# Deeper software pipeline for the opening layernorm: a seven-tile input ring over the probs and pt buffers, four-deep statistics scalars, and rescheduled first projections

A Trainium2 kernel in raw Bass, reviewed for correctness before it was run.

## The reference

~~~python
import numpy as np
import jax
import jax.numpy as jnp
def _softmax(x, axis=-1):
    return jax.nn.softmax(x, axis=axis)
def _gelu(x):
    return jax.nn.gelu(x, approximate=True)
def _silu(x):
    return jax.nn.silu(x)
def _sigmoid(x):
    return jax.nn.sigmoid(x)
def _layernorm(x, axis=-1, eps=1e-05):
    m = jnp.mean(x, axis=axis, keepdims=True)
    v = jnp.var(x, axis=axis, keepdims=True)
    return (x - m) / jnp.sqrt(v + eps)
def _scatter_add(tgt, idx, src, axis=0):
    return tgt.at[idx].add(src)
def _segment_sum(src, seg, n):
    return jax.ops.segment_sum(src, seg, n)
kernel_name = 'mk_sandwich_d1_jaxref_r2_2c6d74'
def setup_inputs(seed: int=0):
    np.random.seed(seed)
    _w = jnp.asarray
    def _L0_attn_setup():
        import jax, jax.numpy as jnp
        import numpy as np
        NUM_HEADS = 16
        key = jax.random.key(seed)
        ks = jax.random.split(key, 9)
        B, S, D = (2, 1024, 1024)
        scale = 1.0 / np.sqrt(D).astype(np.float32)
        x = jax.random.normal(ks[0], (B, S, D), jnp.float32)
        wq = jax.random.normal(ks[1], (D, D), jnp.float32) * scale
        wk = jax.random.normal(ks[2], (D, D), jnp.float32) * scale
        wv = jax.random.normal(ks[3], (D, D), jnp.float32) * scale
        wo = jax.random.normal(ks[4], (D, D), jnp.float32) * scale
        bq = jax.random.normal(ks[5], (D,), jnp.float32) * 0.02
        bk = jax.random.normal(ks[6], (D,), jnp.float32) * 0.02
        bv = jax.random.normal(ks[7], (D,), jnp.float32) * 0.02
        bo = jax.random.normal(ks[8], (D,), jnp.float32) * 0.02
        return {'x': x, 'wq': wq, 'bq': bq, 'wk': wk, 'bk': bk, 'wv': wv, 'bv': bv, 'wo': wo, 'bo': bo}
    _L0_attn_in = _L0_attn_setup()
    def _L0_ffn_setup():
        import jax, jax.numpy as jnp
        import numpy as np
        B, T, D = (4, 512, 1024)
        N, S, H = (8, 8, 8)
        ETA = 1.0
        key = jax.random.key(seed)
        ks = jax.random.split(key, 9)
        return {'x': jax.random.normal(ks[0], (B, T, D), jnp.float32), 'select_weight': jax.random.normal(ks[1], (N, D, S), jnp.float32) / D, 'select_mean_diff': jax.random.normal(ks[2], (N, D), jnp.float32) / D, 'imp_center': jax.random.normal(ks[3], (N,), jnp.float32), 'imp_slope': jax.random.normal(ks[4], (N,), jnp.float32) * 5.0, 'lora_update': jax.random.normal(ks[5], (N, D, H), jnp.float32) * 0.02, 'lora_degen': jax.random.normal(ks[6], (N, D, H), jnp.float32) * 0.02, 'bias_w': jax.random.normal(ks[7], (N, D), jnp.float32) * 0.02, 'debias_w': jax.random.normal(ks[8], (N, D), jnp.float32) * 0.02}
    _L0_ffn_in = _L0_ffn_setup()
    _d = {'L0_attn_x': _L0_attn_in['x'], 'L0_attn_wq': _L0_attn_in['wq'], 'L0_attn_bq': _L0_attn_in['bq'], 'L0_attn_wk': _L0_attn_in['wk'], 'L0_attn_bk': _L0_attn_in['bk'], 'L0_attn_wv': _L0_attn_in['wv'], 'L0_attn_bv': _L0_attn_in['bv'], 'L0_attn_wo': _L0_attn_in['wo'], 'L0_attn_bo': _L0_attn_in['bo'], 'L0_ffn_select_weight': _L0_ffn_in['select_weight'], 'L0_ffn_select_mean_diff': _L0_ffn_in['select_mean_diff'], 'L0_ffn_imp_center': _L0_ffn_in['imp_center'], 'L0_ffn_imp_slope': _L0_ffn_in['imp_slope'], 'L0_ffn_lora_update': _L0_ffn_in['lora_update'], 'L0_ffn_lora_degen': _L0_ffn_in['lora_degen'], 'L0_ffn_bias_w': _L0_ffn_in['bias_w'], 'L0_ffn_debias_w': _L0_ffn_in['debias_w']}
    _x0 = _d['L0_attn_x']
    _d['L0_attn_x'] = jax.random.normal(jax.random.fold_in(jax.random.key(seed), 1), (2, 2048, 1024), dtype=_x0.dtype)
    del _x0
    return _d
def reference(L0_attn_x, L0_attn_wq, L0_attn_bq, L0_attn_wk, L0_attn_bk, L0_attn_wv, L0_attn_bv, L0_attn_wo, L0_attn_bo, L0_ffn_select_weight, L0_ffn_select_mean_diff, L0_ffn_imp_center, L0_ffn_imp_slope, L0_ffn_lora_update, L0_ffn_lora_degen, L0_ffn_bias_w, L0_ffn_debias_w):
    def _L0_attn_ref(x, wq, bq, wk, bk, wv, bv, wo, bo):
        import jax, jax.numpy as jnp
        import numpy as np
        NUM_HEADS = 16
        B, S, D = x.shape
        H = NUM_HEADS
        hd = D // H
        inv_sqrt_hd = jnp.float32(1.0 / np.sqrt(hd))
        q = (x @ wq.T + bq).reshape(B, S, H, hd)
        k = (x @ wk.T + bk).reshape(B, S, H, hd)
        v = (x @ wv.T + bv).reshape(B, S, H, hd)
        scores = jnp.einsum('bqhd,bkhd->bhqk', q, k) * inv_sqrt_hd
        causal = jnp.triu(jnp.ones((S, S), dtype=bool), k=1)
        scores = jnp.where(causal[None, None, :, :], -jnp.inf, scores)
        probs = jax.nn.softmax(scores, axis=-1)
        attn = jnp.einsum('bhqk,bkhd->bqhd', probs, v).reshape(B, S, D)
        return attn @ wo.T + bo
    def _L0_ffn_ref(x, select_weight, select_mean_diff, imp_center, imp_slope, lora_update, lora_degen, bias_w, debias_w):
        import jax, jax.numpy as jnp
        import numpy as np
        B, T, D = (4, 512, 1024)
        N, S, H = (8, 8, 8)
        ETA = 1.0
        x_diff = x[:, None, :, :] - select_mean_diff[None, :, None, :]
        x_diff = x_diff / jnp.linalg.norm(x_diff, axis=3, keepdims=True)
        cont = jnp.einsum('nds,bntd->bnts', select_weight, x_diff) ** 2
        score = cont.sum(axis=-1)
        gate = jax.nn.sigmoid(imp_slope[None, :, None] * (score - imp_center[None, :, None]))
        sel_scale = gate.max(axis=1)[..., None]
        sel_idx = gate.argmax(axis=1)
        debias = jnp.take(debias_w, sel_idx, axis=0)
        bias = jnp.take(bias_w, sel_idx, axis=0)
        upd = jnp.take(lora_update, sel_idx, axis=0)
        dgn = jnp.take(lora_degen, sel_idx, axis=0)
        x_debias = x - debias
        mod_x = jnp.einsum('btdh,btd->bth', upd, x_debias)
        degen_up = jnp.einsum('btdh,bth->btd', dgn, mod_x)
        mod_x_bias = ETA * (bias + degen_up)
        return (1.0 - sel_scale) * x + sel_scale * mod_x_bias
    x = L0_attn_x
    x = x + _layernorm(_L0_attn_ref(_layernorm(x, axis=-1), L0_attn_wq, L0_attn_bq, L0_attn_wk, L0_attn_bk, L0_attn_wv, L0_attn_bv, L0_attn_wo, L0_attn_bo), axis=-1)
    x = x + _layernorm(_L0_ffn_ref(_layernorm(x, axis=-1), L0_ffn_select_weight, L0_ffn_select_mean_diff, L0_ffn_imp_center, L0_ffn_imp_slope, L0_ffn_lora_update, L0_ffn_lora_degen, L0_ffn_bias_w, L0_ffn_debias_w), axis=-1)
    return x
_drawn_inputs = setup_inputs
def setup_inputs(seed=0):
    import zlib
    import numpy as np
    out = dict(_drawn_inputs(seed))
    spreads = {}
    factors = {'L0_attn_bq': 4.513, 'L0_attn_bk': 8.0, 'L0_ffn_debias_w': 5.239}
    for name, (base, spread) in spreads.items():
        noise = np.random.default_rng([zlib.crc32(name.encode()), seed]).standard_normal(out[name].shape)
        drawn = base * np.exp(spread * noise) if base else spread * noise
        out[name] = jnp.asarray(drawn.astype(out[name].dtype))
    for name, factor in factors.items():
        out[name] = (out[name] * factor).astype(out[name].dtype)
    return out
~~~

## The kernel before

This version passed the check below.

Parts that the change does not touch are left out, as marked.

~~~python
import math
from contextlib import ExitStack
import concourse.bass as bass
from concourse import mybir
ALU = mybir.AluOpType
ACT = mybir.ActivationFunctionType
F32 = mybir.dt.float32
F16 = mybir.dt.float16
BF16 = mybir.dt.bfloat16
AX_X = mybir.AxisListType.X
P = 128
B, S, D, H = 2, 2048, 1024, 16
HD = D // H
BH = B * H
KT = D // P
EPS = 1e-5
QT = S // P
N_EXP, N_SEL, N_LOW = 8, 8, 8
FF = N_EXP * N_SEL + N_EXP * N_LOW + N_EXP
LOWS = N_EXP * N_LOW
BIAS_HI, BIAS_LO = LOWS, LOWS + 32
X_SCALE, W_SCALE, QKV_SCALE, P_SCALE = 2.0 ** 4, 2.0 ** 8, 2.0 ** 3, 2.0 ** 8
LOG_P_SCALE = math.log(P_SCALE)
PROJ_UNSCALE = QKV_SCALE / (X_SCALE * W_SCALE)
SOFTMAX_SCALE = HD ** -0.5 / QKV_SCALE ** 2
OUT_UNSCALE = 1.0 / (QKV_SCALE * W_SCALE)
FFN_SCALE = 2.0 ** 12
DOTS_UNSCALE = 1.0 / (X_SCALE * FFN_SCALE)
PAIRS = BH // 2
HALF_PAIRS = PAIRS // B
HEADS = (slice(0, HD), slice(HD, P))
W_COLS = KT * P + P
CHUNK = 8
STEPS = []
# ... lines 35 to 37 left out
NSTEP = len(STEPS)
PER_ROUND = 3
N_ROUND = NSTEP // PER_ROUND
NTASK = 2 * NSTEP
LAG = 3
S_RING, P_RING, HL_RING, PT_RING = 3, 3, 6, 4
N_UNIT = 12
UNITS = {"start": [(m, c) for c in range(4) for m in "kqv"],
# ... lines 46 to 51 left out
KIND = {PAIRS - 1: "last", HALF_PAIRS - 2: "pre", HALF_PAIRS - 1: "turn"}
order_of = lambda p: UNITS["start" if p == 0 else KIND.get(p - 1, "mid")]
WHICH = {"q": 0, "k": 1, "v": 2}
ATOMS = {"q": KT, "k": KT, "v": 4 * KT}
STEPS_PER_UNIT = NSTEP // N_UNIT
last_step = lambda kind, m: STEPS_PER_UNIT * (1 + max(u for u, (n, c) in enumerate(UNITS[kind]) if n == m)) - 1
SPLITS = {kind: {1: "q", last_step(kind, "k") + 1: "k", last_step(kind, "v") + 1: "v"} for kind in ("mid", "pre", "turn")}
SPLITS["last"] = {}
LN_TILES = S // P
NORM_STEPS = [{3 * p + i: 5 + 7 * i for i in range(3)} for p in range(5)] + [{15: 5}] + [{}] * (PAIRS - 6)
TURN_CHUNKS = [0, 1, 3, 2]
TURN_TILES = [4 * c + i for c in TURN_CHUNKS for i in range(4)]
TURN_STEPS = {"pre": {8 + 2 * i: i for i in range(8)}, "turn": {2 * i: 8 + i for i in range(8)}}
START_AT = [4 * (u // 3) + 6 + u % 3 for u in range(N_UNIT)]
FIRST_LATE = min(u for u in range(N_UNIT) if START_AT[u] >= LN_TILES)
def units_ending(kind, i):
    return [i // STEPS_PER_UNIT] if UNITS[kind] and i >= 0 and i % STEPS_PER_UNIT == STEPS_PER_UNIT - 1 else []
def attend_phase(nc, x, w_pairs, unit_in, mask_in, xn_scratch, o_scratch, arena, fin):
    with ExitStack() as ctx:
        sb = lambda name, shape, dt: ctx.enter_context(nc.sbuf_tensor(name, shape, dt))
        psum = lambda name: ctx.enter_context(nc.psum_tensor(name, [P, 512], F32))
        sem = lambda name: ctx.enter_context(nc.semaphore(name))
# ... lines 74 to 93 left out
        o_hl = sb("o_hl", [P, 2, 2, 4, 2 * HD], F16)
        unit_rows = sb("unit_rows", [P, 2, P], BF16)
        mask = sb("mask", [P, 2, P], BF16)
        x_in = sb("x_in", [P, D], F32)
        xn = sb("xn", [P, 2 * D], F16)
        stats = sb("stats_a", [P, 2, 6], F32)
        moments = sb("moments_a", [P, 2], F32)
        var_eps = sb("var_eps_a", [P, 1], F32)
        rstd = sb("rstd_a", [P, 1], F32)
        eps = sb("eps_a", [P, 1], F32)
        minus_half = sb("minus_half_a", [P, 1], F32)
        s_ps = [ctx.enter_context(nc.psum_tensor(f"s_ps{i}", [P, CHUNK * P], F32)) for i in range(S_RING)]
        o_ps, u_ps = psum("o_ps"), psum("u_ps")
        o_acc = o_ps[:, 0:6 * (HD + 1)].rearrange("p (a h f) -> p a h f", a=3, h=2)
        consts_loaded = sem("consts_loaded_a")
        set_done = sem("set_done_a")
        pool_set = sem("pool_set")
        zeros_set = sem("zeros_set")
        xn_stored = sem("xn_stored")
        x_loaded = [sem(f"x_loaded{i}") for i in range(P_RING + 1)]
        stats_done = sem("stats_done_a")
        moments_done = sem("moments_done_a")
        var_done = sem("var_done_a")
        rstd_done = sem("rstd_done_a")
        x_norm_done = sem("x_norm_done")
        xn_hi_done = sem("xn_hi_done")
# ... lines 120 to 176 left out
        def bank_of(p, u):
            return s_ps[S_RING - 1][:, 0:512] if p == 0 and u % 2 else u_ps[:]
        def dst_of(p, m, c, part):
            if m == "v":
                return v[p % 2][:, 4 * c:4 * c + 4, part, :, 0:HD]
            return nat[p % 2][:, 2 * WHICH[m] + part, c * 512:(c + 1) * 512]
        def shaped(m, tile):
            return tile[:].rearrange("p (t h f) -> p t h f", t=4, h=2) if m == "v" else tile[:]
        block = ctx.enter_context(nc.Block())
        @block.sync
        def _(sp):
            def load_x(tile, sem_, b, t):
                sp.dma_start(tile[:], x_view[b, t]).then_inc(sem_, 16)
            def transpose_x(n, i, source):
                tok = i * P
                sp.dma_start_transpose(xt.rearrange("p l k n -> p (l k) n")[:, :, tok:tok + P], source).then_inc(
                    xt_done[n % 4], 16)
            def load_weight(p, m):
                if weight_at(p, m) > 1:
                    sp.wait_ge(w_lo_done, weight_at(p, m) - 1)
                sp.dma_start(w_raw[:], w_pairs[p % HALF_PAIRS, WHICH[m]]).then_inc(w_loaded, 16)
            def transpose_probs(p, i):
                nb = STEPS[i][2]
                for h in range(2):
                    n = NTASK * p + 2 * i + h
                    if n >= PT_RING:
                        sp.wait_ge(pv_done, n - PT_RING + 1)
                    sp.wait_ge(p_lo_done, n + 1)
                    sp.dma_start_transpose(pt[n % PT_RING][:, 0:2 * nb, :], hl[n % HL_RING][:, 0:2 * nb * P]).then_inc(
                        pt_done[n % PT_RING], 16)
            def store_rows(p, half):
# ... lines 208 to 214 left out
            def body(p, kind):
                for i in range(NSTEP):
                    n = TURN_STEPS.get(kind, {}).get(i)
                    if n is not None:
                        tile = TURN_TILES[n]
                        sp.wait_ge(xn_stored, 16 * LN_TILES)
                        sp.wait_ge(unit_done, units_before(HALF_PAIRS - 1, [(m, tile // 4) for m in "qkv"]))
                        transpose_x(LN_TILES + n, tile, xn_scratch[tile])
                    step = step_of(p, i, kind)
                    if step:
                        transpose_probs(*step)
                    for tile, at in NORM_STEPS[p].items():
                        if i == at - 3:
                            if tile >= 1:
                                sp.wait_ge(xn_lo_done, LN_TILES + tile)
                            load_x(x_in, x_loaded[P_RING], 1, tile)
                        if i == at + 2:
                            sp.wait_ge(xn_lo_done, LN_TILES + tile + 1)
                            sp.dma_start(xn_scratch[tile], xn[:]).then_inc(xn_stored, 16)
                    split = next_split(p, kind, i - 1)
                    if split:
                        target, m = split
# ... lines 237 to 243 left out
                    if kind == "last" and i == 0:
                        sp.wait_ge(unit_done, N_UNIT * PAIRS)
                        sp.wait_ge(s_done, NTASK * (PAIRS - 1))
                        sp.wait_ge(mix_set, 2)
# ... lines 248 to 250 left out
                            sp.dma_start(tile, source).then_inc(fin_loaded, 16)
                    if kind == "last" and i >= 4 and i < KT:
                        sp.wait_ge(wo_lo_done, i - 3)
                        sp.dma_start(wo_raw[i % 4], fin["w_view"][i]).then_inc(wo_loaded[i % 4], 16)
                if kind == "last":
                    store_rows(p, 1)
            for i in range(P_RING):
                load_x(probs[i], x_loaded[i], 0, i)
            load_weight(0, "k")
            sp.dma_start(fin["ident"][:], fin["ident_in"]).then_inc(consts_loaded, 16)
            sp.dma_start(unit_rows[:], unit_in).then_inc(consts_loaded, 16)
            sp.dma_start(mask[:], mask_in).then_inc(consts_loaded, 16)
            for i in range(LN_TILES):
                sp.wait_ge(xn_lo_done, i + 1)
                transpose_x(i, i, hl[i % 4][:])
                if i + P_RING < LN_TILES:
                    load_x(probs[i % P_RING], x_loaded[i % P_RING], 0, i + P_RING)
                if i < 2:
                    load_weight(0, "vq"[i])
                if i == 3:
                    load_weight(1, "k")
            load_weight(1, "v")
            load_weight(1, "q")
# ... lines 274 to 278 left out
        def _(pe):
# ... lines 280 to 302 left out
            def times_v(p, i, h):
# ... lines 304 to 306 left out
                if h == 0:
                    pe.wait_ge(unit_lo_done, units_before(p, [("v", c) for c in range((k0 + nb + 3) // 4)]))
                pe.wait_ge(pt_done[n % PT_RING], 16 * (n // PT_RING + 1))
                if first and done >= 1:
                    pe.wait_ge(part_done, done)
# ... lines 312 to 362 left out
            pe.wait_ge(set_done, 2)
            pe.wait_ge(full_done, N_UNIT)
            for i in range(LAG):
                scores(0, i)
            pairs(body)
        @block.vector
        def _(dve):
# ... lines 370 to 374 left out
            def norm_stats(i, tile, loaded, n):
                dve.wait_ge(loaded, 16 * (n + 1))
                for h in range(2):
                    last = nc.vector.bn_stats(stats[:, h, :], tile[:, h * 512:(h + 1) * 512])
                last.then_inc(stats_done, 1)
                dve.wait_ge(stats_done, i + 1)
                if i >= 1:
                    dve.wait_ge(rstd_done, i)
                    dve.wait_ge(x_norm_done, i)
                nc.vector.bn_aggr(moments[:], stats[:].rearrange("p h e -> p (h e)")).then_inc(moments_done, 1)
            def norm_apply(i, tile):
                dve.wait_ge(rstd_done, i + 1)
                nc.vector.tensor_scalar(tile[:], tile[:], moments[:, 0:1], rstd[:], ALU.subtract, ALU.mult).then_inc(
                    x_norm_done, 1)
            def xn_low(i, tile, out):
                dve.wait_ge(xn_hi_done, i + 1)
                nc.vector.scalar_tensor_tensor(out[:, D:2 * D], tile[:], X_SCALE, out[:, 0:D], ALU.mult,
                                               ALU.subtract).then_inc(xn_lo_done, 1)
            def split_weight(p, m):
                dve.wait_ge(w_hi_done, weight_at(p, m))
                if m == "v":
                    nc.vector.tensor_scalar(bv_row[:], w_raw[:, KT * P:W_COLS], QKV_SCALE, None, ALU.mult)
                else:
                    nc.vector.tensor_scalar(bias_cols[:, WHICH[m]:WHICH[m] + 1], w_raw[:, KT * P:KT * P + 1], QKV_SCALE,
                                            None, ALU.mult)
                nc.vector.scalar_tensor_tensor(w[:, WHICH[m], 1, :], w_raw[:, 0:KT * P], W_SCALE, w[:, WHICH[m], 0, :],
                                               ALU.mult, ALU.subtract).then_inc(w_lo_done, 1)
            def unit_full(p, u):
                m, c = order_of(p)[u]
                bank = bank_of(p, u)
                dve.wait_ge(unit_done, N_UNIT * p + u + 1)
                dve.wait_ge(w_lo_done, weight_at(p, m))
                if N_UNIT * p + u >= 2:
                    dve.wait_ge(unit_lo_done, N_UNIT * p + u - 1)
                if m == "v":
                    nc.vector.scalar_tensor_tensor(full[u % 2][:].rearrange("p (t f) -> p t f", t=4),
                                                   bank.rearrange("p (t f) -> p t f", t=4), PROJ_UNSCALE,
                                                   bv_row[:].unsqueeze(1).broadcast_to([P, 4, P]), ALU.mult,
                                                   ALU.add).then_inc(full_done, 1)
                else:
                    nc.vector.tensor_scalar(full[u % 2][:], bank, PROJ_UNSCALE,
                                            bias_cols[:, WHICH[m]:WHICH[m] + 1], ALU.mult, ALU.add).then_inc(full_done, 1)
            def row_max(p, i):
                r, (t, k0, nb, acc) = i // PER_ROUND, STEPS[i]
                for h in range(2):
# ... lines 420 to 424 left out
                    nc.vector.tensor_scalar(exp_bias[:, r, acc, h:h + 1], neg_max[:, r, acc, h:h + 1], SOFTMAX_SCALE,
                                            LOG_P_SCALE, ALU.mult, ALU.add).then_inc(bias_done, 1)
            def row_min(p, r):
                n = N_ROUND * p + r
# ... lines 429 to 448 left out
            def output_sum(p, r):
                n = N_ROUND * p + r
                dve.wait_ge(part_done, n + 1)
                if n >= 1:
                    dve.wait_ge(long_done, n)
                nc.vector.tensor_reduce(o_long[:], o_part[:].rearrange("p c h f -> p h f c"), AX_X, ALU.add).then_inc(
                    sum_done, 1)
                dve.wait_ge(sum_done, n + 1)
                nc.vector.reciprocal(inv_long[:], o_long[:, :, HD]).then_inc(inv_long_done, 1)
            def center_wo(k):
                raw = wo_raw[k % 4]
                dve.wait_ge(wo_loaded[k % 4], 16 * (k // 4 + 1))
                for h in range(2):
                    last = nc.vector.bn_stats(stats[:, h, :], raw[:, h * 512:(h + 1) * 512])
                last.then_inc(wo_stats, 1)
                dve.wait_ge(wo_stats, k + 1)
                nc.vector.bn_aggr(moments[:], stats[:].rearrange("p h e -> p (h e)")).then_inc(wo_moments, 1)
                dve.wait_ge(wo_moments, k + 1)
                nc.vector.tensor_scalar(raw, raw, moments[:, 0:1], W_SCALE, ALU.subtract, ALU.mult).then_inc(wo_centered, 1)
            def wo_low(k):
                dve.wait_ge(wo_hi_done, k + 1)
                nc.vector.tensor_tensor(fin["w_lo"][:, k, :], wo_raw[k % 4], fin["w_hi"][:, k, :], ALU.subtract).then_inc(
                    wo_lo_done, 1)
            def center_rows(n, row):
                for h in range(2):
                    last = nc.vector.bn_stats(stats[:, h, :], row[:, h * 512:(h + 1) * 512])
                last.then_inc(fin_stats, 1)
                dve.wait_ge(fin_stats, n + 1)
                nc.vector.bn_aggr(moments[:], stats[:].rearrange("p h e -> p (h e)")).then_inc(fin_moments, 1)
                dve.wait_ge(fin_moments, n + 1)
                nc.vector.tensor_scalar(row, row, moments[:, 0:1], None, ALU.subtract).then_inc(fin_centered, 1)
            def split_ffn_weights():
                low, bias_hi, bias_lo = slice(0, LOWS), slice(BIAS_HI, BIAS_HI + N_EXP), slice(BIAS_LO, BIAS_LO + N_EXP)
                dve.wait_ge(fin_centered, 3)
                for to, raw, rows, scale in (("ffn_hi", "ffn_w", slice(0, P), FFN_SCALE),
                                             ("mix_w1", "degen", slice(0, P), W_SCALE),
                                             ("mix_w2", "bias", bias_hi, W_SCALE), ("bias_hi", "bias", bias_lo, W_SCALE)):
                    nc.vector.tensor_scalar(fin[to][rows], fin[raw][rows], scale, None, ALU.mult).then_inc(
                        ffn_hi_done, 1)
                dve.wait_ge(ffn_hi_done, 4)
# ... lines 489 to 493 left out
            def body(p, kind):
                for i in range(NSTEP):
# ... lines 496 to 507 left out
                    if split:
                        split_weight(*split)
                    if i % PER_ROUND == 0:
                        row_min(p, i // PER_ROUND)
                    for tile, at in NORM_STEPS[p].items():
                        if i == at:
                            norm_stats(LN_TILES + tile, x_in, x_loaded[P_RING], tile)
                        if i == at + 1:
                            norm_apply(LN_TILES + tile, x_in)
                        if i == at + 2:
                            xn_low(LN_TILES + tile, x_in, xn)
                    if kind == "last":
                        if i == 0:
                            dve.wait_ge(unit_done, N_UNIT * PAIRS)
                            nc.vector.memset(fin["mix_w2"][:], 0.0).then_inc(mix_set, 1)
                            nc.vector.memset(fin["bias"][:], 0.0).then_inc(mix_set, 1)
                        if 2 <= i < 2 + KT:
# ... lines 525 to 530 left out
                                center_rows(n, fin[row][:])
                        if i == 15:
                            split_ffn_weights()
                if kind == "last":
                    output_read(p, N_ROUND - 1)
                    output_sum(p, N_ROUND - 1)
            norm_stats(0, probs[0], x_loaded[0], 0)
            for i in range(LN_TILES):
                norm_apply(i, probs[i % P_RING])
                if i + 1 < LN_TILES:
                    norm_stats(i + 1, probs[(i + 1) % P_RING], x_loaded[(i + 1) % P_RING], (i + 1) // P_RING)
                xn_low(i, probs[i % P_RING], hl[i % 4])
                if i < 3:
                    split_weight(0, "kvq"[i])
                for u in range(FIRST_LATE):
                    if i == START_AT[u]:
                        unit_full(0, u)
            for u in range(FIRST_LATE, N_UNIT):
                unit_full(0, u)
            split_weight(1, "k")
            for i in range(LAG):
                row_max(0, i)
                if i == 1:
                    split_weight(1, "v")
            pairs(body)
        @block.scalar
        def _(act):
            def xn_high(i, tile, out):
                act.wait_ge(x_norm_done, i + 1)
                nc.scalar.activation(out[:, 0:D], tile[:], ACT.Copy, scale=X_SCALE).then_inc(xn_hi_done, 1)
            def split_weight(p, m):
                act.wait_ge(w_loaded, 16 * weight_at(p, m))
                if p >= 1:
                    act.wait_ge(unit_done, units_before(p - 1, [(m, c) for c in range(4)]))
                nc.scalar.activation(w[:, WHICH[m], 0, :], w_raw[:, 0:KT * P], ACT.Copy, scale=W_SCALE).then_inc(
                    w_hi_done, 1)
            def unit_high(p, u):
                m, c = order_of(p)[u]
                act.wait_ge(full_done, N_UNIT * p + u + 1)
                if m == "v" and p >= 2:
                    act.wait_ge(pv_done, NTASK * (p - 1))
                if m != "v" and p >= 2:
                    act.wait_ge(s_done, NTASK * (p - 1))
                nc.scalar.activation(dst_of(p, m, c, 0), shaped(m, full[u % 2]), ACT.Copy).then_inc(unit_hi_done, 1)
            def exponentials(p, i, h):
                r, (t, k0, nb, acc) = i // PER_ROUND, STEPS[i]
                n = NTASK * p + 2 * i + h
                act.wait_ge(bias_done, n + 1)
                if n >= P_RING:
                    act.wait_ge(p_lo_done, n - P_RING + 1)
                nc.scalar.activation(probs[n % P_RING][:, 0:nb * P], s_ps[n % S_RING][:, 0:nb * P], ACT.Exp,
                                     bias=exp_bias[:, r, acc, h:h + 1], scale=SOFTMAX_SCALE).then_inc(exp_done, 1)
                act.wait_ge(exp_done, n + 1)
                if n >= HL_RING:
                    old = n - HL_RING
                    act.wait_ge(pt_done[old % PT_RING], 16 * (old // PT_RING + 1))
                nc.scalar.activation(hl[n % HL_RING][:, 0:nb * P], probs[n % P_RING][:, 0:nb * P], ACT.Copy).then_inc(
                    p_hi_done, 1)
            def chunk_factors(p, r):
# ... lines 590 to 597 left out
            def rows_high(n):
# ... lines 599 to 602 left out
                nc.scalar.activation(o_hl[:, 0].rearrange("p w t c -> p (w t c)"),
                                     o_rows[:].rearrange("p w t h f -> p (w t h f)"), ACT.Copy).then_inc(o_hi_done, 1)
            def wo_high(k):
                act.wait_ge(wo_centered, k + 1)
                nc.scalar.activation(fin["w_hi"][:, k, :], wo_raw[k % 4], ACT.Copy).then_inc(wo_hi_done, 1)
            def body(p, kind):
                for i in range(NSTEP):
# ... lines 610 to 626 left out
                    if kind == "last" and 2 <= i < 2 + KT:
                        wo_high(i - 2)
                    for tile, at in NORM_STEPS[p].items():
                        if i == at + 1:
                            if tile > 0:
                                act.wait_ge(xn_stored, 16 * tile)
                            xn_high(LN_TILES + tile, x_in, xn)
                if kind == "last":
                    rows_high(2 * p + 1)
            for i in range(LN_TILES):
                if i >= 4:
                    act.wait_ge(xt_done[i % 4], 16 * (i // 4))
                xn_high(i, probs[i % P_RING], hl[i % 4])
                if i < 3:
                    split_weight(0, "kvq"[i])
                for u in range(FIRST_LATE):
                    if i == START_AT[u]:
                        unit_high(0, u)
            for u in range(FIRST_LATE, N_UNIT):
                unit_high(0, u)
            split_weight(1, "k")
            for i in range(4):
                act.wait_ge(xt_done[i], 64)
            act.wait_ge(xn_lo_done, LN_TILES)
            for i in range(LAG):
                for h in range(2):
                    exponentials(0, i, h)
# ... lines 654 to 657 left out
        def _(pool):
            nc.gpsimd.memset(eps[:], EPS).then_inc(pool_set, 1)
            nc.gpsimd.memset(minus_half[:], -0.5).then_inc(pool_set, 1)
            pool.wait_ge(pool_set, 2)
            def norm_scale(i):
                pool.wait_ge(moments_done, i + 1)
                nc.gpsimd.tensor_tensor(var_eps[:], moments[:, 1:2], eps[:], ALU.add).then_inc(var_done, 1)
                pool.wait_ge(var_done, i + 1)
                nc.gpsimd.tensor_tensor(rstd[:], var_eps[:], minus_half[:], ALU.pow).then_inc(rstd_done, 1)
            def probs_low(p, i, h):
                n, w = NTASK * p + 2 * i + h, STEPS[i][2] * P
                pool.wait_ge(p_hi_done, n + 1)
                hi = hl[n % HL_RING][:, 0:w]
                nc.gpsimd.tensor_tensor(hl[n % HL_RING][:, w:2 * w], probs[n % P_RING][:, 0:w], hi,
                                        ALU.subtract).then_inc(p_lo_done, 1)
            def unit_low(p, u):
                m, c = order_of(p)[u]
                pool.wait_ge(unit_hi_done, N_UNIT * p + u + 1)
                nc.gpsimd.tensor_tensor(dst_of(p, m, c, 1), shaped(m, full[u % 2]), dst_of(p, m, c, 0),
                                        ALU.subtract).then_inc(unit_lo_done, 1)
            def long_rows(p, r):
                n = N_ROUND * p + r
                pool.wait_ge(inv_long_done, n + 1)
                if n >= 4:
                    pool.wait_ge(o_lo_done, n // 4)
                nc.gpsimd.tensor_tensor(o_rows[:, 0, STEPS[PER_ROUND * r][0] % 4], o_long[:, :, 0:HD],
                                        inv_long[:].unsqueeze(2).broadcast_to([P, 2, HD]), ALU.mult).then_inc(
                    long_done, 1)
            def rows_low(n):
                pool.wait_ge(o_hi_done, n + 1)
                hi, lo = (o_hl[:, part].rearrange("p w t c -> p (w t c)") for part in range(2))
                nc.gpsimd.tensor_tensor(lo, o_rows[:].rearrange("p w t h f -> p (w t h f)"), hi, ALU.subtract).then_inc(
                    o_lo_done, 1)
            def body(p, kind):
# ... lines 692 to 706 left out
                    for tile, at in NORM_STEPS[p].items():
                        if i == at:
                            norm_scale(LN_TILES + tile)
                if kind == "last":
                    long_rows(p, N_ROUND - 1)
                    rows_low(2 * p + 1)
            for i in range(LN_TILES):
                norm_scale(i)
                for u in range(FIRST_LATE):
                    if i == START_AT[u]:
                        unit_low(0, u)
            for u in range(FIRST_LATE, N_UNIT):
                unit_low(0, u)
            for i in range(LAG):
# ... lines 721 to 723 left out
def finish_inputs(nc, ctx, x, o_scratch, wo, b_o, ident_in, ffn_in, ffn_probe, ffn_mix, own_in, rank_in, center, slope):
    arena = ctx.enter_context(nc.sbuf_tensor("arena", [P, 2 * KT * S], F16))
# ... lines 726 to 734 left out
    fin = dict(
        arena=arena,
        ident=ctx.enter_context(nc.sbuf_tensor("ident_bc", [P, P], F32)),
# ... lines 738 to 767 left out
def finish_phase(nc, fin, out):
    with ExitStack() as ctx:
        sb = lambda name, shape, dt: ctx.enter_context(nc.sbuf_tensor(name, shape, dt))
        psum = lambda name, shape: ctx.enter_context(nc.psum_tensor(name, shape, F32))
        sem = lambda name: ctx.enter_context(nc.semaphore(name))
        ring = lambda n, name, shape, dt: [sb(f"{name}{i}", shape, dt) for i in range(n)]
        NT = B * QT
        HALF = 512
        halves = [slice(0, HALF), slice(HALF, D)]
        SEL, LOW, DIF = slice(0, 64), slice(64, 128), slice(128, 136)
        DIST_SCALE = X_SCALE ** 2 / D
# ... lines 779 to 866 left out
        def _(sp):
            def load_x(m):
                if m >= XIN:
                    sp.wait_ge(x1_done, m - XIN + 1)
                sp.dma_start(x_in[m % XIN][:], x_view[m // QT, m % QT]).then_inc(x_loaded[m % XIN], 16)
            def load_o(m):
                if m >= OT:
# ... lines 874 to 962 left out
        def _(dve):
# ... lines 964 to 967 left out
            def attention_out(m, h):
# ... lines 969 to 972 left out
                nc.vector.scalar_tensor_tensor(attn[m % 2][:, halves[h]], proj_ps[m % 2][h][:], OUT_UNSCALE,
                                               bo_row[:, halves[h]], ALU.mult, ALU.add).then_inc(attn_done, 1)
            def residual(m):
                dve.wait_ge(attn_rstd_done, m + 1)
                dve.wait_ge(x_loaded[m % XIN], 16 * (m // XIN + 1))
                if m >= X1:
                    dve.wait_ge(result_done, m - X1 + 1)
                    dve.wait_ge(x2_done, m - X1 + 1)
                nc.vector.scalar_tensor_tensor(x1[m % X1][:], attn[m % 2][:], attn_rstd[m % SC][:], x_in[m % XIN][:],
                                               ALU.mult, ALU.add).then_inc(x1_done, 1)
            def x1_stats(m):
                dve.wait_ge(x1_done, m + 1)
# ... lines 985 to 988 left out
                if m >= SC:
                    dve.wait_ge(norm2_done, m - SC + 1)
                    dve.wait_ge(shift_done, m - SC + 1)
                nc.vector.bn_aggr(moments[m % SC][:], stats[:].rearrange("p h e -> p (h e)")).then_inc(moments_done, 1)
            GATE_STEPS = 18
            num, dist, inv, score, off, logit, gate1, gate, first, chosen = (select[:, i, :] for i in range(10))
# ... lines 995 to 1000 left out
            def gate_logits(m):
# ... lines 1002 to 1005 left out
                nc.vector.scalar_tensor_tensor(dist, dots_ps[:, DIF], -2.0 * DOTS_UNSCALE * DIST_SCALE, offsets[:, DIF],
                                               ALU.mult, ALU.add).then_inc(dots_read, 1)
                settled()
                dve.wait_ge(dots_read, m + 1)
# ... lines 1010 to 1020 left out
            def gates(m):
# ... lines 1022 to 1052 left out
                assert count[0] == GATE_STEPS * (m + 1), count
                nc.vector.tensor_tensor(mix[:, LOWS:P], low_rank[:], mix[:, 0:LOWS], ALU.subtract).then_inc(mix_done, 1)
            def ffn_out(m):
                dve.wait_ge(mixed_done, 2 * m + 2)
# ... lines 1057 to 1059 left out
                nc.vector.scalar_tensor_tensor(y[m % 2][:], x2[m % X2][:], sel_rest[m % 2][:], mixed[m % 2][:], ALU.mult,
                                               ALU.add).then_inc(y_done, 1)
            def last_residual(m):
                dve.wait_ge(y_rstd_done, m + 1)
                if m >= 2:
                    dve.wait_ge(stored[m % 2], 16 * (m // 2))
                nc.vector.scalar_tensor_tensor(result[m % 2][:], y[m % 2][:], y_rstd[m % SC][:], x1[m % X1][:], ALU.mult,
                                               ALU.add).then_inc(result_done, 1)
            def step(m, has):
                if has(-1):
# ... lines 1070 to 1082 left out
                if m == 1:
                    dve.wait_ge(offsets_ps_done, 1)
                    nc.vector.tensor_copy(offsets[:, 0:128], dots_ps[:, 0:128]).then_inc(offsets_done, 1)
                    nc.vector.tensor_scalar(offsets[:, DIF], dots_ps[:, DIF], DIST_SCALE, None, ALU.mult).then_inc(
                        offsets_done, 1)
                    dve.wait_ge(offsets_done, 2)
# ... lines 1089 to 1093 left out
        def _(act):
# ... lines 1095 to 1101 left out
            def x2_norm(m):
# ... lines 1103 to 1106 left out
                nc.scalar.activation(x2[m % X2][:], x1[m % X1][:], ACT.Identity, bias=shift[m % SC][:],
                                     scale=x1_rstd[m % SC][:]).then_inc(x2_done, 1)
            def x2_high(m):
                act.wait_ge(x2_done, m + 1)
                if m >= 2:
                    act.wait_ge(x2t_loaded[m % 2], 16 * (m // 2))
                nc.scalar.activation(x2_hl[m % 2][:, 0:D], x2[m % X2][:], ACT.Copy).then_inc(x2_hi_done, 1)
            def gate_exp(m):
                act.wait_ge(logit_done, m + 1)
                nc.scalar.activation(select[:, 6, :], select[:, 5, :], ACT.Exp, scale=-1.0).then_inc(gate_exp_done, 1)
            def mix_transposed(m):
                act.wait_ge(mix_ps_done, m + 1)
                if m >= 1:
                    act.wait_ge(ffn_done, 2 * m)
                nc.scalar.activation(mix_t[:], mix_ps[:], ACT.Copy).then_inc(mix_t_done, 1)
            def ffn_gated(m):
                for h in range(2):
# ... lines 1124 to 1126 left out
                    nc.scalar.activation(mixed[m % 2][:, halves[h]], ffn_ps[h][:], ACT.Copy,
                                         scale=sel_out[m % 2][:]).then_inc(mixed_done, 1)
            def y_squares(m):
                act.wait_ge(y_done, m + 1)
# ... lines 1131 to 1149 left out
        @block.gpsimd
        def _(pool):
            nc.gpsimd.memset(minus_half[:], -0.5).then_inc(set_done, 1)
            pool.wait_ge(set_done, 1)
            def zero_mean_rstd(m, total, var, rstd, total_done, var_done, rstd_done, read):
                pool.wait_ge(total_done, m + 1)
                if m >= SC:
                    pool.wait_ge(read, m - SC + 1)
                nc.gpsimd.tensor_scalar(var[m % SC][:], total[m % SC][:], 1.0 / D, EPS, ALU.mult, ALU.add).then_inc(
                    var_done, 1)
                pool.wait_ge(var_done, m + 1)
                nc.gpsimd.tensor_tensor(rstd[m % SC][:], var[m % SC][:], minus_half[:], ALU.pow).then_inc(rstd_done, 1)
            def x2_scale(m):
                at = m % SC
                pool.wait_ge(moments_done, m + 1)
                if m >= SC:
                    pool.wait_ge(x2_done, m - SC + 1)
                    pool.wait_ge(dots_read, m - SC + 1)
                nc.gpsimd.tensor_scalar(neg_mean[at][:], moments[at][:, 0:1], -1.0, None, ALU.mult)
                nc.gpsimd.tensor_scalar(x1_var[at][:], moments[at][:, 1:2], EPS, X_SCALE ** -2, ALU.add, ALU.mult).then_inc(
                    x1_var_done, 1)
                pool.wait_ge(x1_var_done, m + 1)
                nc.gpsimd.tensor_tensor(x1_rstd[at][:], x1_var[at][:], minus_half[:], ALU.pow).then_inc(x1_rstd_done, 1)
                pool.wait_ge(x1_rstd_done, m + 1)
                nc.gpsimd.tensor_tensor(shift[at][:], neg_mean[at][:], x1_rstd[at][:], ALU.mult).then_inc(shift_done, 1)
                nc.gpsimd.tensor_tensor(part2[at][:], moments[at][:, 1:2], x1_rstd[at][:], ALU.mult).then_inc(part2_done, 1)
                pool.wait_ge(part2_done, m + 1)
                nc.gpsimd.tensor_tensor(norm2[at][:], part2[at][:], x1_rstd[at][:], ALU.mult).then_inc(norm2_done, 1)
            def x2_low(m):
                pool.wait_ge(x2_hi_done, m + 1)
                if m >= 2:
                    pool.wait_ge(x2t_loaded[m % 2], 16 * (m // 2))
                nc.gpsimd.tensor_tensor(x2_hl[m % 2][:, D:2 * D], x2[m % X2][:], x2_hl[m % 2][:, 0:D],
                                        ALU.subtract).then_inc(x2_lo_done, 1)
# ... lines 1184 to 1193 left out
def attention_ffn(nc, x, w_pairs, w_o, b_o, ffn_in, ffn_probe, ffn_mix, center, slope, ident, unit_rows, mask, own,
                  rank, out):
    xn_scratch = nc.dram_tensor("xn_scratch", (S // P, P, 2 * D), F16, kind="Internal").ap()
    o_scratch = nc.dram_tensor("o_scratch", (B, QT, P, 2, D), F16, kind="Internal").ap()
# ... lines 1198 to 1201 left out
def kernel(L0_attn_x, L0_attn_wq, L0_attn_bq, L0_attn_wk, L0_attn_bk, L0_attn_wv, L0_attn_bv, L0_attn_wo, L0_attn_bo,
# ... lines 1203 to 1219 left out
    by_half = lambda m: np.tile(m.reshape(2, HD, P).transpose(1, 0, 2), (2, 1, 1)).astype(ml_dtypes.bfloat16)
# ... lines 1221 to 1239 left out
    for name, array in arrays.items():
        array = np.ascontiguousarray(array)
        given[f"in_{name}"] = array
        aps.append(nc.dram_tensor(f"in_{name}", array.shape, mybir.dt.from_np(array.dtype), kind="ExternalInput").ap())
    aps.append(nc.dram_tensor("out", (B * S, D), F32, kind="ExternalOutput").ap())
# ... lines 1245 to 1248 left out
~~~

## The change

The opening layernorm over sixteen row tiles is meant to run with more loads and more statistics in flight. The input ring grows from three tiles to seven by borrowing the four `pt` buffers, idle until attention starts, as float32 views. `moments`, `var_eps` and `rstd` become rings of four, so Vector can compute statistics two tiles ahead while GpSimd computes the reciprocal deviation and Scalar makes the high half. Low halves trail by one tile, the first projection units move two trips later, and the next pair's k weights are split before the last unit.

~~~diff
--- before.py
+++ after.py
@@ -61,9 +61,10 @@
 NORM_STEPS = [{3 * p + i: 5 + 7 * i for i in range(3)} for p in range(5)] + [{15: 5}] + [{}] * (PAIRS - 6)
 TURN_CHUNKS = [0, 1, 3, 2]
 TURN_TILES = [4 * c + i for c in TURN_CHUNKS for i in range(4)]
 TURN_STEPS = {"pre": {8 + 2 * i: i for i in range(8)}, "turn": {2 * i: 8 + i for i in range(8)}}
-START_AT = [4 * (u // 3) + 6 + u % 3 for u in range(N_UNIT)]
+START_AT = [4 * (u // 3) + 8 + u % 3 for u in range(N_UNIT)]
+X_RING = P_RING + PT_RING
 FIRST_LATE = min(u for u in range(N_UNIT) if START_AT[u] >= LN_TILES)
 def units_ending(kind, i):
     return [i // STEPS_PER_UNIT] if UNITS[kind] and i >= 0 and i % STEPS_PER_UNIT == STEPS_PER_UNIT - 1 else []
 def attend_phase(nc, x, w_pairs, unit_in, mask_in, xn_scratch, o_scratch, arena, fin):
@@ -96,11 +97,11 @@
         mask = sb("mask", [P, 2, P], BF16)
         x_in = sb("x_in", [P, D], F32)
         xn = sb("xn", [P, 2 * D], F16)
         stats = sb("stats_a", [P, 2, 6], F32)
-        moments = sb("moments_a", [P, 2], F32)
-        var_eps = sb("var_eps_a", [P, 1], F32)
-        rstd = sb("rstd_a", [P, 1], F32)
+        moments = [sb(f"moments_a{i}", [P, 2], F32) for i in range(4)]
+        var_eps = [sb(f"var_eps_a{i}", [P, 1], F32) for i in range(4)]
+        rstd = [sb(f"rstd_a{i}", [P, 1], F32) for i in range(4)]
         eps = sb("eps_a", [P, 1], F32)
         minus_half = sb("minus_half_a", [P, 1], F32)
         s_ps = [ctx.enter_context(nc.psum_tensor(f"s_ps{i}", [P, CHUNK * P], F32)) for i in range(S_RING)]
         o_ps, u_ps = psum("o_ps"), psum("u_ps")
@@ -109,9 +110,9 @@
         set_done = sem("set_done_a")
         pool_set = sem("pool_set")
         zeros_set = sem("zeros_set")
         xn_stored = sem("xn_stored")
-        x_loaded = [sem(f"x_loaded{i}") for i in range(P_RING + 1)]
+        x_loaded = [sem(f"x_loaded{i}") for i in range(X_RING + 1)]
         stats_done = sem("stats_done_a")
         moments_done = sem("moments_done_a")
         var_done = sem("var_done_a")
         rstd_done = sem("rstd_done_a")
@@ -179,15 +180,16 @@
         def dst_of(p, m, c, part):
             if m == "v":
                 return v[p % 2][:, 4 * c:4 * c + 4, part, :, 0:HD]
             return nat[p % 2][:, 2 * WHICH[m] + part, c * 512:(c + 1) * 512]
+        x_first = [t[:] for t in probs] + [t[:].rearrange("p b n -> p (b n)").bitcast(F32) for t in pt]
         def shaped(m, tile):
             return tile[:].rearrange("p (t h f) -> p t h f", t=4, h=2) if m == "v" else tile[:]
         block = ctx.enter_context(nc.Block())
         @block.sync
         def _(sp):
             def load_x(tile, sem_, b, t):
-                sp.dma_start(tile[:], x_view[b, t]).then_inc(sem_, 16)
+                sp.dma_start(tile, x_view[b, t]).then_inc(sem_, 16)
             def transpose_x(n, i, source):
                 tok = i * P
                 sp.dma_start_transpose(xt.rearrange("p l k n -> p (l k) n")[:, :, tok:tok + P], source).then_inc(
                     xt_done[n % 4], 16)
@@ -226,9 +228,9 @@
                     for tile, at in NORM_STEPS[p].items():
                         if i == at - 3:
                             if tile >= 1:
                                 sp.wait_ge(xn_lo_done, LN_TILES + tile)
-                            load_x(x_in, x_loaded[P_RING], 1, tile)
+                            load_x(x_in[:], x_loaded[X_RING], 1, tile)
                         if i == at + 2:
                             sp.wait_ge(xn_lo_done, LN_TILES + tile + 1)
                             sp.dma_start(xn_scratch[tile], xn[:]).then_inc(xn_stored, 16)
                     split = next_split(p, kind, i - 1)
@@ -253,19 +255,21 @@
                         sp.wait_ge(wo_lo_done, i - 3)
                         sp.dma_start(wo_raw[i % 4], fin["w_view"][i]).then_inc(wo_loaded[i % 4], 16)
                 if kind == "last":
                     store_rows(p, 1)
-            for i in range(P_RING):
-                load_x(probs[i], x_loaded[i], 0, i)
+            load_x(x_first[0], x_loaded[0], 0, 0)
+            load_x(x_first[1], x_loaded[1], 0, 1)
             load_weight(0, "k")
+            for i in range(2, X_RING):
+                load_x(x_first[i], x_loaded[i], 0, i)
             sp.dma_start(fin["ident"][:], fin["ident_in"]).then_inc(consts_loaded, 16)
             sp.dma_start(unit_rows[:], unit_in).then_inc(consts_loaded, 16)
             sp.dma_start(mask[:], mask_in).then_inc(consts_loaded, 16)
             for i in range(LN_TILES):
                 sp.wait_ge(xn_lo_done, i + 1)
                 transpose_x(i, i, hl[i % 4][:])
-                if i + P_RING < LN_TILES:
-                    load_x(probs[i % P_RING], x_loaded[i % P_RING], 0, i + P_RING)
+                if i + X_RING < LN_TILES:
+                    load_x(x_first[i % X_RING], x_loaded[i % X_RING], 0, i + X_RING)
                 if i < 2:
                     load_weight(0, "vq"[i])
                 if i == 3:
                     load_weight(1, "k")
@@ -377,19 +381,19 @@
                 for h in range(2):
                     last = nc.vector.bn_stats(stats[:, h, :], tile[:, h * 512:(h + 1) * 512])
                 last.then_inc(stats_done, 1)
                 dve.wait_ge(stats_done, i + 1)
-                if i >= 1:
-                    dve.wait_ge(rstd_done, i)
-                    dve.wait_ge(x_norm_done, i)
-                nc.vector.bn_aggr(moments[:], stats[:].rearrange("p h e -> p (h e)")).then_inc(moments_done, 1)
+                if i >= 4:
+                    dve.wait_ge(rstd_done, i - 3)
+                    dve.wait_ge(x_norm_done, i - 3)
+                nc.vector.bn_aggr(moments[i % 4][:], stats[:].rearrange("p h e -> p (h e)")).then_inc(moments_done, 1)
             def norm_apply(i, tile):
                 dve.wait_ge(rstd_done, i + 1)
-                nc.vector.tensor_scalar(tile[:], tile[:], moments[:, 0:1], rstd[:], ALU.subtract, ALU.mult).then_inc(
+                nc.vector.tensor_scalar(tile, tile, moments[i % 4][:, 0:1], rstd[i % 4][:], ALU.subtract, ALU.mult).then_inc(
                     x_norm_done, 1)
             def xn_low(i, tile, out):
                 dve.wait_ge(xn_hi_done, i + 1)
-                nc.vector.scalar_tensor_tensor(out[:, D:2 * D], tile[:], X_SCALE, out[:, 0:D], ALU.mult,
+                nc.vector.scalar_tensor_tensor(out[:, D:2 * D], tile, X_SCALE, out[:, 0:D], ALU.mult,
                                                ALU.subtract).then_inc(xn_lo_done, 1)
             def split_weight(p, m):
                 dve.wait_ge(w_hi_done, weight_at(p, m))
                 if m == "v":
@@ -461,11 +465,11 @@
                 for h in range(2):
                     last = nc.vector.bn_stats(stats[:, h, :], raw[:, h * 512:(h + 1) * 512])
                 last.then_inc(wo_stats, 1)
                 dve.wait_ge(wo_stats, k + 1)
-                nc.vector.bn_aggr(moments[:], stats[:].rearrange("p h e -> p (h e)")).then_inc(wo_moments, 1)
+                nc.vector.bn_aggr(moments[0][:], stats[:].rearrange("p h e -> p (h e)")).then_inc(wo_moments, 1)
                 dve.wait_ge(wo_moments, k + 1)
-                nc.vector.tensor_scalar(raw, raw, moments[:, 0:1], W_SCALE, ALU.subtract, ALU.mult).then_inc(wo_centered, 1)
+                nc.vector.tensor_scalar(raw, raw, moments[0][:, 0:1], W_SCALE, ALU.subtract, ALU.mult).then_inc(wo_centered, 1)
             def wo_low(k):
                 dve.wait_ge(wo_hi_done, k + 1)
                 nc.vector.tensor_tensor(fin["w_lo"][:, k, :], wo_raw[k % 4], fin["w_hi"][:, k, :], ALU.subtract).then_inc(
                     wo_lo_done, 1)
@@ -473,11 +477,11 @@
                 for h in range(2):
                     last = nc.vector.bn_stats(stats[:, h, :], row[:, h * 512:(h + 1) * 512])
                 last.then_inc(fin_stats, 1)
                 dve.wait_ge(fin_stats, n + 1)
-                nc.vector.bn_aggr(moments[:], stats[:].rearrange("p h e -> p (h e)")).then_inc(fin_moments, 1)
+                nc.vector.bn_aggr(moments[0][:], stats[:].rearrange("p h e -> p (h e)")).then_inc(fin_moments, 1)
                 dve.wait_ge(fin_moments, n + 1)
-                nc.vector.tensor_scalar(row, row, moments[:, 0:1], None, ALU.subtract).then_inc(fin_centered, 1)
+                nc.vector.tensor_scalar(row, row, moments[0][:, 0:1], None, ALU.subtract).then_inc(fin_centered, 1)
             def split_ffn_weights():
                 low, bias_hi, bias_lo = slice(0, LOWS), slice(BIAS_HI, BIAS_HI + N_EXP), slice(BIAS_LO, BIAS_LO + N_EXP)
                 dve.wait_ge(fin_centered, 3)
                 for to, raw, rows, scale in (("ffn_hi", "ffn_w", slice(0, P), FFN_SCALE),
@@ -510,13 +514,13 @@
                     if i % PER_ROUND == 0:
                         row_min(p, i // PER_ROUND)
                     for tile, at in NORM_STEPS[p].items():
                         if i == at:
-                            norm_stats(LN_TILES + tile, x_in, x_loaded[P_RING], tile)
+                            norm_stats(LN_TILES + tile, x_in[:], x_loaded[X_RING], tile)
                         if i == at + 1:
-                            norm_apply(LN_TILES + tile, x_in)
+                            norm_apply(LN_TILES + tile, x_in[:])
                         if i == at + 2:
-                            xn_low(LN_TILES + tile, x_in, xn)
+                            xn_low(LN_TILES + tile, x_in[:], xn)
                     if kind == "last":
                         if i == 0:
                             dve.wait_ge(unit_done, N_UNIT * PAIRS)
                             nc.vector.memset(fin["mix_w2"][:], 0.0).then_inc(mix_set, 1)
@@ -533,22 +537,30 @@
                             split_ffn_weights()
                 if kind == "last":
                     output_read(p, N_ROUND - 1)
                     output_sum(p, N_ROUND - 1)
-            norm_stats(0, probs[0], x_loaded[0], 0)
+            def first_stats(i):
+                norm_stats(i, x_first[i % X_RING], x_loaded[i % X_RING], i // X_RING)
+            def first_low(i):
+                xn_low(i, x_first[i % X_RING], hl[i % 4])
+            first_stats(0)
+            first_stats(1)
             for i in range(LN_TILES):
-                norm_apply(i, probs[i % P_RING])
-                if i + 1 < LN_TILES:
-                    norm_stats(i + 1, probs[(i + 1) % P_RING], x_loaded[(i + 1) % P_RING], (i + 1) // P_RING)
-                xn_low(i, probs[i % P_RING], hl[i % 4])
+                norm_apply(i, x_first[i % X_RING])
+                if i + 2 < LN_TILES:
+                    first_stats(i + 2)
+                if i >= 1:
+                    first_low(i - 1)
                 if i < 3:
                     split_weight(0, "kvq"[i])
                 for u in range(FIRST_LATE):
                     if i == START_AT[u]:
                         unit_full(0, u)
+            first_low(LN_TILES - 1)
             for u in range(FIRST_LATE, N_UNIT):
                 unit_full(0, u)
-            split_weight(1, "k")
+                if u == N_UNIT - 2:
+                    split_weight(1, "k")
             for i in range(LAG):
                 row_max(0, i)
                 if i == 1:
                     split_weight(1, "v")
@@ -556,9 +568,9 @@
         @block.scalar
         def _(act):
             def xn_high(i, tile, out):
                 act.wait_ge(x_norm_done, i + 1)
-                nc.scalar.activation(out[:, 0:D], tile[:], ACT.Copy, scale=X_SCALE).then_inc(xn_hi_done, 1)
+                nc.scalar.activation(out[:, 0:D], tile, ACT.Copy, scale=X_SCALE).then_inc(xn_hi_done, 1)
             def split_weight(p, m):
                 act.wait_ge(w_loaded, 16 * weight_at(p, m))
                 if p >= 1:
                     act.wait_ge(unit_done, units_before(p - 1, [(m, c) for c in range(4)]))
@@ -629,23 +641,24 @@
                     for tile, at in NORM_STEPS[p].items():
                         if i == at + 1:
                             if tile > 0:
                                 act.wait_ge(xn_stored, 16 * tile)
-                            xn_high(LN_TILES + tile, x_in, xn)
+                            xn_high(LN_TILES + tile, x_in[:], xn)
                 if kind == "last":
                     rows_high(2 * p + 1)
             for i in range(LN_TILES):
                 if i >= 4:
                     act.wait_ge(xt_done[i % 4], 16 * (i // 4))
-                xn_high(i, probs[i % P_RING], hl[i % 4])
+                xn_high(i, x_first[i % X_RING], hl[i % 4])
                 if i < 3:
                     split_weight(0, "kvq"[i])
                 for u in range(FIRST_LATE):
                     if i == START_AT[u]:
                         unit_high(0, u)
             for u in range(FIRST_LATE, N_UNIT):
                 unit_high(0, u)
-            split_weight(1, "k")
+                if u == N_UNIT - 2:
+                    split_weight(1, "k")
             for i in range(4):
                 act.wait_ge(xt_done[i], 64)
             act.wait_ge(xn_lo_done, LN_TILES)
             for i in range(LAG):
@@ -660,11 +673,13 @@
             nc.gpsimd.memset(minus_half[:], -0.5).then_inc(pool_set, 1)
             pool.wait_ge(pool_set, 2)
             def norm_scale(i):
                 pool.wait_ge(moments_done, i + 1)
-                nc.gpsimd.tensor_tensor(var_eps[:], moments[:, 1:2], eps[:], ALU.add).then_inc(var_done, 1)
+                if i >= 4:
+                    pool.wait_ge(x_norm_done, i - 3)
+                nc.gpsimd.tensor_tensor(var_eps[i % 4][:], moments[i % 4][:, 1:2], eps[:], ALU.add).then_inc(var_done, 1)
                 pool.wait_ge(var_done, i + 1)
-                nc.gpsimd.tensor_tensor(rstd[:], var_eps[:], minus_half[:], ALU.pow).then_inc(rstd_done, 1)
+                nc.gpsimd.tensor_tensor(rstd[i % 4][:], var_eps[i % 4][:], minus_half[:], ALU.pow).then_inc(rstd_done, 1)
             def probs_low(p, i, h):
                 n, w = NTASK * p + 2 * i + h, STEPS[i][2] * P
                 pool.wait_ge(p_hi_done, n + 1)
                 hi = hl[n % HL_RING][:, 0:w]
@@ -709,10 +724,13 @@
                             norm_scale(LN_TILES + tile)
                 if kind == "last":
                     long_rows(p, N_ROUND - 1)
                     rows_low(2 * p + 1)
+            norm_scale(0)
+            norm_scale(1)
             for i in range(LN_TILES):
-                norm_scale(i)
+                if i + 2 < LN_TILES:
+                    norm_scale(i + 2)
                 for u in range(FIRST_LATE):
                     if i == START_AT[u]:
                         unit_low(0, u)
             for u in range(FIRST_LATE, N_UNIT):
~~~

## The check

The check is the build for the chip, then a run in the instruction-level simulator with its race detector on. The run must end, and the outputs must be finite and agree with the reference within bounds. The ways it can end:

A. it passes
B. a data race: two accesses to the same memory (SBUF, PSUM or DRAM) that nothing orders, a PSUM bank conflict among them
C. a semaphore race: a wait that different increments can meet, or an increment or clear that is not ordered with a wait and can change what the wait sees
D. deadlock or hang: instructions wait on each other for ever, whether the build finds the cycle, the simulator stops, or the run times out
E. NaN or inf turns up in an output or on the way
F. wrong values: finite, but they differ from the reference by more than the check allows
G. a read of memory that was never written or still holds another tile's data, or an access out of bounds
H. the build refuses the kernel: no space, an operand or instruction that the hardware rules do not allow, or a check of the builder such as low-precision accumulation
I. the chip stops the program with an error

## The review, before the run

**Input ring.** `X_RING` is 7. A `pt` tile appears to hold 16·128 two-byte values, which is 1024 float32 and matches `D`. `load_x` for tile i+7 follows `sp.wait_ge(xn_lo_done, i + 1)`. Vector's low half itself waited on `xn_hi_done`, so both readers of the slot are finished. The waits `16 * (i // X_RING + 1)` match for tiles 0 to 15, each semaphore has one DMA in flight, and `x_in` moves to index 7 consistently. Safe.

**First attention use of `probs`, `pt`, `hl`.** Scalar waits for `xt_done` at 64 on all four semaphores and for `xn_lo_done` at 16 before any exponential. `transpose_probs` needs `p_lo_done`, which follows from those. Safe.

**Rings of four.** `bn_aggr` for tile i≥4 waits `rstd_done` and `x_norm_done` at i−3, covering GpSimd's and Vector's reads of that `moments` slot. GpSimd waits `x_norm_done` at i−3 before reusing `var_eps` and `rstd`. Safe.

**Hang.** Vector runs stats 0 and 1, then per trip apply(i), stats(i+2), low(i−1), split, unit.
- GpSimd's scale(i+2) needs only stats(i+2).
- The v weight load needs `xn_lo_done` 1 and `w_lo_done` 1. Both come before Vector's v split in trip 1.
- The q load needs both at 2, and both come before the q split in trip 2.
- `START_AT` is now 8, 9, 10, 12, 13, 14, 16…, so `FIRST_LATE` is 6. Unit u needs low(4c+3), issued in trip 4c+4, before trip 4c+8.

No cycle was found.

**Early k split.** It sits after unit 10 on both engines. The last k unit is 9. Scalar's wait on `unit_done` protects `w`. Scalar's split follows `unit_high(0, 10)`, so `w_hi_done` 4 also covers Vector's read of `bias_cols` in unit 9. Safe.

**`stats`, the least trusted place.** It is still one `[P, 2, 6]` buffer. Each `norm_stats` writes it with two `bn_stats`, waits `stats_done`, and reads it in `bn_aggr`, which increments `moments_done`. Nothing in `norm_stats` waits for the previous `bn_aggr` before the next `bn_stats`.

In the old order, `norm_apply(i)` stood between stats(i) and stats(i+1). Its `dve.wait_ge(rstd_done, i + 1)` came back through GpSimd's wait on `moments_done` i+1, so `bn_aggr(i)` was complete.

Now `first_stats(0)` and `first_stats(1)` are adjacent. The only wait between `bn_aggr(0)` reading `stats` and `bn_stats(1)` overwriting it is `x_loaded[1]`, a DMA that says nothing about Vector.

The steady loop has the same gap. Before stats(i+2) stands apply(i), whose wait proves `bn_aggr(i)` complete. The previous reader is `bn_aggr(i+1)`. The `rstd_done`/`x_norm_done` waits come after the new `bn_stats`, concern tiles four back, and start only at i=4.

Program order on Vector is the only protection. The Trainium skill's VectorE page says the drain between instructions is not a data-visibility fence. It measures read-after-write hazards, and this one is write-after-read, so the chip may well give right numbers.

The code, however, treats same-engine ordering as needing a semaphore: Vector waits on its own `x_norm_done` before reusing `moments`, and GpSimd on its own `o_lo_done` before reusing `o_rows`. Unsignalled writes such as `bias_cols` are covered by a later increment on the same engine that is waited on. No such increment covers `bn_aggr`. A detector that orders by completion reports this pair. A wait on `moments_done` at i before the `bn_stats`, or a ringed `stats`, would close it.

**Numerics and space.** The arithmetic is unchanged. The new scalars add tens of bytes per partition, or a few hundred with padding, and four semaphores. SBUF looks well filled, so a small allocation risk remains.

Chances: A 33, B 56, C 2, D 2, E 1, F 1, G 1, H 4, I 0.
Forecast: B.

## The result

The version failed with a data race.

~~~text
RaceCondition: Single-core race (core 0)
WRITE(stats_a) without proper synchronization with prior op READ(stats_a) which is DVE instruction #7, but this WRITE is only synchronized with DVE instructions through #6.
Prior Instruction I-32599 : DVE BNStatsAggregate wait:S[stats_done_a]>=1 out=[dt.float32@moments_a0_set:[[2, 128], [1, 2]]] in=[dt.float32@stats_a_set:[[12, 128], [1, 12]]]  update:S[moments_done_a]++1
Current Instruction I-32601 : DVE BNStats wait:S[x_loaded1]>=16 out=[dt.float32@stats_a_set:[[12, 128], [1, 6]]] in=[dt.float32@probs1_set:[[1024, 128], [1, 512]]] 
~~~

## The repair

A later version passed the same check. Against the failing version:

~~~diff
--- before.py
+++ after.py
@@ -372,18 +372,20 @@
         @block.vector
         def _(dve):
             for i in range(2):
                 nc.vector.memset(v[i][:].rearrange("p t l h f -> p (t l h f)"), 0.0).then_inc(zeros_set, 1)
             dve.wait_ge(zeros_set, 2)
             for i in range(2):
                 nc.vector.memset(v[i][:, :, 0, :, HD:HD + 1], 1.0).then_inc(set_done, 1)
             def norm_stats(i, tile, loaded, n):
                 dve.wait_ge(loaded, 16 * (n + 1))
+                if i >= 1:
+                    dve.wait_ge(moments_done, i)
                 for h in range(2):
                     last = nc.vector.bn_stats(stats[:, h, :], tile[:, h * 512:(h + 1) * 512])
                 last.then_inc(stats_done, 1)
                 dve.wait_ge(stats_done, i + 1)
                 if i >= 4:
                     dve.wait_ge(rstd_done, i - 3)
                     dve.wait_ge(x_norm_done, i - 3)
                 nc.vector.bn_aggr(moments[i % 4][:], stats[:].rearrange("p h e -> p (h e)")).then_inc(moments_done, 1)
             def norm_apply(i, tile):
~~~

## Why

**The fault.** `stats` is a single `[P, 2, 6]` buffer that every `norm_stats` call uses again. Each call writes it with two `bn_stats`, waits `dve.wait_ge(stats_done, i + 1)`, and reads it in `bn_aggr`, which increments `moments_done`. That wait orders the read after the write. In the failing version nothing inside `norm_stats` orders the next call's write after this call's read.

Before the change the ordering came from outside the function. `norm_apply(i, ...)` stood between the statistics of tile i and of tile i+1. Its `dve.wait_ge(rstd_done, i + 1)` depends on GpSimd, which first passes `pool.wait_ge(moments_done, i + 1)`. So `bn_aggr` of tile i had completed before the next `bn_stats`. The change puts two calls side by side:

`first_stats(0)`
`first_stats(1)`

**The numbers.** The context lines of the repair show four memsets at the head of the Vector block, two from each of two loops of two trips. With the two `bn_stats` of tile 0 they make Vector instructions 1 to 6, and the `bn_aggr` of tile 0 is number 7. The message's "DVE instruction #7" is that `bn_aggr`, with `update:S[moments_done_a]++1`.

The last Vector progress Vector has waited on is `stats_done` at 1, raised by number 6. This is the message's "only synchronized with DVE instructions through #6". The reported write is the first `bn_stats` of tile 1: its input is `probs1_set` and its only wait is `S[x_loaded1]>=16`. That DMA is issued without waiting on Vector, so it says nothing about number 7.

**The same gap in the loop.** In trip i the wait before `first_stats(i + 2)` is the `rstd_done` wait of `norm_apply(i)`. It proves `bn_aggr(i)` complete, while the latest reader of `stats` is `bn_aggr(i+1)`. The new waits at `if i >= 4:` stand after the `bn_stats` and concern tiles four back. This recurrence is read from the code; the tool stopped at the first pair.

**The repair.** It adds two lines before the `bn_stats` loop:

`if i >= 1:`
`dve.wait_ge(moments_done, i)`

In the code shown of `attend_phase`, only the `bn_aggr` in `norm_stats` increments that function's `moments_done`; `center_wo` and `center_rows` use `wo_moments` and `fin_moments`. A count of i therefore means that the `bn_aggr` of tiles 0 to i−1 have completed. This orders every later write of `stats` in `norm_stats` after the preceding read, in the prologue and in every trip. It is a real ordering on the completion of the reader, not a way round the check. It adds no cycle, because the awaited instruction is earlier in Vector's own order.

For the second batch's tiles in the pair bodies the wait is redundant, since `norm_apply` of the previous tile already lies between. The seven-tile input ring, the rings of four, the moved units and the early k split are unchanged in the repaired version, and it passed.

**Not settled.** No run shows whether the race would change any value in the simulator. A ring of two or more `stats` buffers, with waits to match, would also be possible; not run.

## On a chip

The evidence does not settle it: the VectorE skill page says that the drain between Vector instructions is no data-visibility fence, but its measured failures are stale reads after a write, whereas here a write follows a read on one in-order engine. Harm would mean `bn_stats` of tile 1 overwriting statistics that `bn_aggr` of tile 0 has yet to read, giving a wrong mean or variance for those rows; nothing shown measures that, and the checker's objection is all that is established.

## The review in hindsight

The review was right and named the exact pair. The deciding step was to ask what had kept the old single `stats` buffer safe. It found that the protection lay outside `norm_stats`: the `rstd_done` wait of `norm_apply`, returning through GpSimd. It then saw that `first_stats(0)` and `first_stats(1)` now stand with nothing between them but a DMA wait.

It followed the same gap into the steady loop by comparing which `bn_aggr` the wait proves complete with which one last read the buffer. It also judged from the kernel's own habits, such as Vector waiting on its own `x_norm_done`, that program order on one engine would not satisfy the check. The wait it proposed, on `moments_done` at i before the `bn_stats`, is the repair that passed. Its caution about the chip is also in line with what is shown.

## What to carry to other kernels

When a pipeline is deepened, list every scratch buffer of the stage, and check for each, whether or not it was given more slots, which wait orders a write after the previous reader of the same slot. A buffer left single may have been protected only by a wait in another function that used to stand between two uses; after the reordering, work out which trip that wait now proves complete. In this run the race detector did not take program order on Vector as ordering: for a write after a read, look for a wait that can be met only after the reader has completed.
